# Split-precision (float32r) token embedding, and the residual carried in the PSUM accumulator of the expert output

A Trainium2 kernel in raw Bass, reviewed for correctness before it was run.

## The reference

~~~python
import numpy as np
import jax
import jax.numpy as jnp
def _softmax(x, axis=-1):
    return jax.nn.softmax(x, axis=axis)
def _gelu(x):
    return jax.nn.gelu(x, approximate=True)
def _silu(x):
    return jax.nn.silu(x)
def _sigmoid(x):
    return jax.nn.sigmoid(x)
def _layernorm(x, axis=-1, eps=1e-05):
    m = jnp.mean(x, axis=axis, keepdims=True)
    v = jnp.var(x, axis=axis, keepdims=True)
    return (x - m) / jnp.sqrt(v + eps)
def _scatter_add(tgt, idx, src, axis=0):
    return tgt.at[idx].add(src)
def _segment_sum(src, seg, n):
    return jax.ops.segment_sum(src, seg, n)
kernel_name = 'mk_vit_tower_d1_tok_img1024_r4_658b71'
def setup_inputs(seed: int=0):
    np.random.seed(seed)
    _w = jnp.asarray
    def _rec_inputs():
        import jax
        import jax.numpy as jnp
        _rk = jax.random.key(seed)
        x = 7.57192e-06 + 1.00007 * jax.random.normal(jax.random.fold_in(_rk, 1), (32, 3, 64, 64), jnp.float32)
        return x
    x = _rec_inputs()
    def _L0_tok_setup():
        import jax, jax.numpy as jnp
        import numpy as np
        IMG = 224
        PATCH = 16
        C_IN = 3
        D = 256
        B = 64
        PATCH_DIM = C_IN * PATCH * PATCH
        key = jax.random.key(seed)
        k1, k2, k3 = jax.random.split(key, 3)
        x = jax.random.normal(k1, (B, C_IN, IMG, IMG), dtype=jnp.float32)
        W = jax.random.normal(k2, (D, PATCH_DIM), dtype=jnp.float32) * (1.0 / np.sqrt(PATCH_DIM))
        b = jax.random.normal(k3, (D,), dtype=jnp.float32) * 0.02
        return {'x': x, 'W': W, 'b': b}
    _L0_tok_all = _L0_tok_setup()
    _L0_tok_in = {k: v for k, v in _L0_tok_all.items() if k in ('W', 'b')}
    del _L0_tok_all
    def _L0_attn_setup():
        import jax, jax.numpy as jnp
        import numpy as np
        EMB, HEADS, HIDDEN = (256, 16, 64)
        BS, N = (2, 512)
        key = jax.random.key(seed)
        ks = jax.random.split(key, 7)
        s_in = 1.0 / np.sqrt(EMB)
        s_u = 1.0 / np.sqrt(HEADS * HIDDEN)
        return {'x': jax.random.normal(ks[0], (BS, N, EMB), dtype=jnp.float32), 'w_q': jax.random.uniform(ks[1], (EMB, HEADS * HIDDEN), jnp.float32, -s_in, s_in), 'w_k': jax.random.uniform(ks[2], (EMB, HEADS * HIDDEN), jnp.float32, -s_in, s_in), 'w_v': jax.random.uniform(ks[3], (EMB, HEADS * HIDDEN), jnp.float32, -s_in, s_in), 'w_u': jax.random.uniform(ks[4], (HEADS * HIDDEN, EMB), jnp.float32, -s_u, s_u), 'b_u': jax.random.uniform(ks[5], (EMB,), jnp.float32, -s_u, s_u)}
    _L0_attn_all = _L0_attn_setup()
    _L0_attn_in = {k: v for k, v in _L0_attn_all.items() if k in ('w_q', 'w_k', 'w_v', 'w_u', 'b_u')}
    del _L0_attn_all
    def _L0_ffn_setup():
        import jax, jax.numpy as jnp
        import numpy as np
        H = 256
        E = 32
        I = 128
        TOP_K = 6
        IS = 256
        NORM_MIN = 1e-12
        B, S = (2, 256)
        key = jax.random.key(seed)
        ks = jax.random.split(key, 8)
        sc = 0.02
        return {'hidden_states': jax.random.normal(ks[0], (B, S, H), jnp.float32), 'router_weight': jax.random.normal(ks[1], (E, H), jnp.float32) * sc, 'e_score_bias': jnp.zeros((E,), jnp.float32), 'gate_up_proj': jax.random.normal(ks[2], (E, 2 * I, H), jnp.float32) * sc, 'down_proj': jax.random.normal(ks[3], (E, H, I), jnp.float32) * sc, 'shared_gate_w': jax.random.normal(ks[4], (IS, H), jnp.float32) * sc, 'shared_up_w': jax.random.normal(ks[5], (IS, H), jnp.float32) * sc, 'shared_down_w': jax.random.normal(ks[6], (H, IS), jnp.float32) * sc}
    _L0_ffn_all = _L0_ffn_setup()
    _L0_ffn_in = {k: v for k, v in _L0_ffn_all.items() if k in ('router_weight', 'e_score_bias', 'gate_up_proj', 'down_proj', 'shared_gate_w', 'shared_up_w', 'shared_down_w')}
    del _L0_ffn_all
    return {'x': x, 'L0_tok_W': _L0_tok_in['W'], 'L0_tok_b': _L0_tok_in['b'], 'L0_attn_w_q': _L0_attn_in['w_q'], 'L0_attn_w_k': _L0_attn_in['w_k'], 'L0_attn_w_v': _L0_attn_in['w_v'], 'L0_attn_w_u': _L0_attn_in['w_u'], 'L0_attn_b_u': _L0_attn_in['b_u'], 'L0_ffn_router_weight': _L0_ffn_in['router_weight'], 'L0_ffn_e_score_bias': _L0_ffn_in['e_score_bias'], 'L0_ffn_gate_up_proj': _L0_ffn_in['gate_up_proj'], 'L0_ffn_down_proj': _L0_ffn_in['down_proj'], 'L0_ffn_shared_gate_w': _L0_ffn_in['shared_gate_w'], 'L0_ffn_shared_up_w': _L0_ffn_in['shared_up_w'], 'L0_ffn_shared_down_w': _L0_ffn_in['shared_down_w']}
def reference(x, L0_tok_W, L0_tok_b, L0_attn_w_q, L0_attn_w_k, L0_attn_w_v, L0_attn_w_u, L0_attn_b_u, L0_ffn_router_weight, L0_ffn_e_score_bias, L0_ffn_gate_up_proj, L0_ffn_down_proj, L0_ffn_shared_gate_w, L0_ffn_shared_up_w, L0_ffn_shared_down_w):
    import jax
    import jax.numpy as jnp
    def _L0_tok_ref(x, W, b):
        import jax, jax.numpy as jnp
        import numpy as np
        IMG = 224
        PATCH = 16
        C_IN = 3
        D = 256
        B = 64
        PATCH_DIM = C_IN * PATCH * PATCH
        Bx, C, H, Wd = x.shape
        p = PATCH
        Hp, Wp = (H // p, Wd // p)
        patches = x.reshape(Bx, C, Hp, p, Wp, p).transpose(0, 2, 3, 1, 4, 5)
        patches = patches.reshape(Bx, -1, PATCH_DIM)
        return jnp.einsum('bnp,dp->bnd', patches, W) + b
    def _L0_attn_ref(x, w_q, w_k, w_v, w_u, b_u):
        import jax, jax.numpy as jnp
        import numpy as np
        EMB, HEADS, HIDDEN = (256, 16, 64)
        BS, N = (2, 512)
        bs, n, emb = x.shape
        h, hd = (HEADS, HIDDEN)
        q = (x @ w_q).reshape(bs, n, h, hd)
        k = (x @ w_k).reshape(bs, n, h, hd)
        v = (x @ w_v).reshape(bs, n, h, hd)
        scale = 1.0 / jnp.sqrt(jnp.asarray(hd, dtype=x.dtype))
        q = q * scale
        k = k * scale
        dot = jnp.einsum('bqhd,bkhd->bhqk', q, k)
        causal = jnp.tril(jnp.ones((n, n), dtype=bool))
        dot = jnp.where(causal, dot, jnp.asarray(-jnp.inf, dtype=dot.dtype))
        att = jax.nn.softmax(dot, axis=-1)
        out = jnp.einsum('bhqk,bkhd->bqhd', att, v).reshape(bs, n, h * hd)
        return out @ w_u + b_u
    def _L0_ffn_ref(hidden_states, router_weight, e_score_bias, gate_up_proj, down_proj, shared_gate_w, shared_up_w, shared_down_w):
        import jax, jax.numpy as jnp
        import numpy as np
        H = 256
        E = 32
        I = 128
        TOP_K = 6
        IS = 256
        NORM_MIN = 1e-12
        B, S = (2, 256)
        b, s, h = hidden_states.shape
        x = hidden_states.reshape(-1, h)
        T = x.shape[0]
        shared_out = jax.nn.silu(x @ shared_gate_w.T) * (x @ shared_up_w.T) @ shared_down_w.T
        xf = x.astype(jnp.float32)
        router_logits = xf @ router_weight.T
        routing_weights = jax.nn.softmax(router_logits, axis=-1)
        corrected = routing_weights + e_score_bias
        _, top_idx = jax.lax.top_k(corrected, TOP_K)
        top_w = jnp.take_along_axis(routing_weights, top_idx, axis=-1)
        top_w = top_w / jnp.clip(top_w.sum(axis=-1, keepdims=True), NORM_MIN)
        top_w = top_w.astype(x.dtype)
        combine = jnp.zeros((T, E), x.dtype).at[jnp.arange(T)[:, None], top_idx].add(top_w)
        gu = jnp.einsum('th,eih->tei', x, gate_up_proj)
        gate, up = jnp.split(gu, 2, axis=-1)
        hmid = jax.nn.silu(gate) * up
        y = jnp.einsum('tei,ehi->teh', hmid, down_proj)
        out = jnp.einsum('teh,te->th', y, combine) + shared_out
        return out.reshape(b, s, h)
    h = _L0_tok_ref(x, L0_tok_W, L0_tok_b)
    h = h + _L0_attn_ref(_layernorm(h, axis=-1), L0_attn_w_q, L0_attn_w_k, L0_attn_w_v, L0_attn_w_u, L0_attn_b_u)
    h = h + _L0_ffn_ref(_layernorm(h, axis=-1), L0_ffn_router_weight, L0_ffn_e_score_bias, L0_ffn_gate_up_proj, L0_ffn_down_proj, L0_ffn_shared_gate_w, L0_ffn_shared_up_w, L0_ffn_shared_down_w)
    return h
_drawn_inputs = setup_inputs
def setup_inputs(seed=0):
    import zlib
    import numpy as np
    out = dict(_drawn_inputs(seed))
    spreads = {'L0_ffn_e_score_bias': (0.0, 0.8)}
    factors = {'L0_attn_w_q': 8.0,
     'L0_attn_w_k': 8.0,
     'L0_attn_b_u': 3.118,
     'L0_ffn_router_weight': 8.0,
     'L0_ffn_gate_up_proj': 8.0,
     'L0_ffn_down_proj': 8.0,
     'L0_ffn_shared_gate_w': 3.419,
     'L0_ffn_shared_up_w': 3.426,
     'L0_ffn_shared_down_w': 3.409}
    for name, (base, spread) in spreads.items():
        noise = np.random.default_rng([zlib.crc32(name.encode()), seed]).standard_normal(out[name].shape)
        drawn = base * np.exp(spread * noise) if base else spread * noise
        out[name] = jnp.asarray(drawn.astype(out[name].dtype))
    for name, factor in factors.items():
        out[name] = (out[name] * factor).astype(out[name].dtype)
    return out
~~~

## The kernel before

This version passed the check below.

Parts that the change does not touch are left out, as marked.

~~~python
from contextlib import ExitStack
import concourse.bass as bass
from concourse import mybir
P = 128
F32 = mybir.dt.float32
F32R = mybir.dt.float32r
I32 = mybir.dt.int32
U32 = mybir.dt.uint32
ALU = mybir.AluOpType
ACT = mybir.ActivationFunctionType
AX_X = mybir.AxisListType.X
BANK = 512
BLOCK = 32
SEQ = 16
HEAD = 64
TOP_K = 6
LN_EPS = 1e-5
NORM_MIN = 1e-12
MASKED = -3.0e38
MASK_COPIES = 8
LIST = 36
CTL_N = LIST
C_IDENT = 0
C_MASK = C_IDENT + P
C_IOTA = C_MASK + MASK_COPIES * BLOCK
C_BEFORE = C_IOTA + TOP_K * 32
C_SLOT = C_BEFORE + 32
C_NUMBER = C_SLOT + LIST
C_ONE = C_NUMBER + 1
C_EPS = C_ONE + 1
C_COLS = C_EPS + 1
def vit_block(nc, xp_d, w_tok_d, b_tok_d, wq_d, wk_d, wv_d, wu_d, bu_d, router_d, ebias_d, experts_d,
              consts_d, out_d):
    KP = xp_d.shape[0]
    T = xp_d.shape[2]
    NT = T // P
    D = w_tok_d.shape[2]
    KD = D // P
    DA = wq_d.shape[2]
    NG = DA // P
    NITEM = experts_d.shape[0]
    E = router_d.shape[2]
    SHARED = NITEM - E
    EARLY = 2
    GU = KD * 2 * P
    ITEM = GU + D
    RAW = 4
    SCORE_SCALE = 1.0 / HEAD
    comb_d = nc.dram_tensor("combine_rows", [E, T], F32, kind="Internal").ap()
    with ExitStack() as ctx:
        def sb(name, shape, dt=F32):
            return ctx.enter_context(nc.sbuf_tensor(name, shape, dt))
        def sem(name):
            return ctx.enter_context(nc.semaphore(name))
        ps = [ctx.enter_context(nc.psum_tensor(f"bank{i}", [P, BANK], F32)) for i in range(2)]
        score_ps = [ctx.enter_context(nc.psum_tensor(f"score_ps{i}", [P, 2 * BANK], F32)) for i in range(2)]
        ps += [ctx.enter_context(nc.psum_tensor(f"bank{i}", [P, BANK], F32)) for i in range(6, 8)]
        banks = {0: score_ps[0][:, 0:BANK], 1: score_ps[0][:, BANK:2 * BANK],
                 2: score_ps[1][:, 0:BANK], 3: score_ps[1][:, BANK:2 * BANK],
                 4: ps[0][:, :], 5: ps[1][:, :], 6: ps[2][:, :], 7: ps[3][:, :]}
        consts = sb("consts", [P, C_COLS])
        ident = consts[:, C_IDENT:C_IDENT + P]
        mask8 = consts[:, C_MASK:C_MASK + MASK_COPIES * BLOCK].rearrange("p (a c) -> p a c", c=BLOCK)
        iota6 = consts[:, C_IOTA:C_IOTA + TOP_K * E]
        before = consts[0:E, C_BEFORE:C_BEFORE + E]
        slots = consts[0:E, C_SLOT:C_SLOT + LIST]
        number = consts[0:E, C_NUMBER:C_NUMBER + 1]
        one_col = consts[:, C_ONE:C_ONE + 1]
        eps_col = consts[:, C_EPS:C_EPS + 1]
        warm = sb("warm", [P, BANK], mybir.dt.bfloat16)
        b_tok = sb("b_tok", [1, D])
        one_row = sb("one_row", [1, P])
        b_u = sb("b_u", [P, D])
        e_bias = sb("e_bias", [P, E])
        xp = sb("xp", [P, KP * T])
        raw = xp[:, 0:RAW * ITEM].rearrange("p (r n) -> p r n", r=RAW)
        w_tok = sb("w_tok", [P, KP, D])
        stage = sb("stage", [P, 3 * KD * DA])
        stage3 = stage[:, :].rearrange("p (w k n) -> p w k n", w=3, k=KD)
        wu_raw = stage[:, 0:KD * DA].rearrange("p (g n) -> p g n", g=NG)
        tail = KD * DA
        comb_bc = stage[:, tail:tail + RAW * T].rearrange("p (r n) -> p r n", r=RAW)
# ... lines 83 to 91 left out
        hm_lo = w_lo[:, tail:tail + 2 * T].rearrange("p (r n) -> p r n", r=2)
        wu_hi = sb("wu_hi", [P, NG, D], F32R)
        wu_lo = sb("wu_lo", [P, NG, D], F32R)
        rt_raw = sb("rt_raw", [P, KD, E])
        rt_hi = sb("rt_hi", [P, KD, P], F32R)
# ... lines 97 to 106 left out
        k_t = sb("k_t", [P, 2, T])
        v_sb = sb("v_sb", [P, NT, DA])
        A8 = MASK_COPIES
        sc = sb("sc", [P, A8, BLOCK])
        pr = sb("pr", [P, 2, A8, BLOCK])
        mx = sb("mx", [P, A8])
        sm = sb("sm", [P, A8])
        ri = sb("ri", [P, A8])
        pn = sb("pn", [P, A8, BLOCK])
        p_t = sb("p_t", [P, 2, A8, P])
        o_hi = sb("o_hi", [P, NG, T], F32R)
        o_lo = sb("o_lo", [P, NG, T], F32R)
        rl = sb("rl", [P, NT, E])
        re_ = sb("re", [P, NT, E])
        rw = sb("rw", [P, NT, E])
        corr = sb("corr", [P, NT, E])
        top8 = sb("top8", [P, NT, 8])
        idx8 = sb("idx8", [P, NT, 8], U32)
        idxf = sb("idxf", [P, NT, 8])
        chosen = sb("chosen", [P, NT, E])
        picked = sb("picked", [P, NT, E])
        comb = sb("comb", [P, NT, E])
# ... lines 129 to 131 left out
        b8 = sb("b8", [1, 8])
        bi8 = sb("bi8", [1, 8], U32)
        bif = sb("bif", [1, 8])
        early_row = sb("early_row", [1, EARLY, E])
        early_col = sb("early_col", [E, EARLY])
        early_sel = sb("early_sel", [E, EARLY, P])
        late = sb("late", [E, 1])
        place = sb("place", [E, LIST])
        ctl = sb("ctl", [1, CTL_N + 1], I32)
        h2_t = v_sb[:, 0, 0:KD * T].rearrange("p (k n) -> p k n", k=KD)
        o_sb = v_sb[:, 1, 0:KD * T].rearrange("p (k n) -> p k n", k=KD)
        logits_t = v_sb[0:E, 2, 0:T]
        comb_t = v_sb[0:E, 2, T:2 * T]
        hit = v_sb[:, 3, 0:NT * TOP_K * E].rearrange("p (t k e) -> p t k e", t=NT, k=TOP_K)
        tok_in = [sem(f"tok_in{c}") for c in range(KP)]
        const_in = sem("const_in")
        bias_in = sem("bias_in")
        ebias_in = sem("ebias_in")
        small_in = sem("small_in")
        warm_ok = sem("warm_ok")
        rt_zero = sem("rt_zero")
        one_ok = sem("one_ok")
        early_ok = sem("early_ok")
        row_ok = sem("row_ok")
        col_mm = sem("col_mm")
        sel_ok = sem("sel_ok")
        lt_ok = sem("lt_ok")
        lt_mm = sem("lt_mm")
        cb_mm = sem("cb_mm")
        w_in = [sem(f"w_in{i}") for i in range(3)]
        wu_in = sem("wu_in")
        raw_in = [sem(f"raw_in{i}") for i in range(RAW)]
        cb_in = [sem(f"cb_in{i}") for i in range(RAW)]
        comb_out = sem("comb_out")
        tok_mm = sem("tok_mm")
        h_ready = sem("h_ready")
        var_ok = sem("var_ok")
# ... lines 169 to 202 left out
        comb_ok = sem("comb_ok")
        ct_mm = sem("ct_mm")
        cnt_mm = sem("cnt_mm")
        ct_ok = sem("ct_ok")
        act_ok = sem("act_ok")
        pos_mm = sem("pos_mm")
        place_ok = sem("place_ok")
        list_mm = sem("list_mm")
        ctl_ok = sem("ctl_ok")
        h2_ps = sem("h2_ps")
        h2_ok = sem("h2_ok")
        gu_hi_ok = sem("gu_hi_ok")
        gu_lo_ok = sem("gu_lo_ok")
        dn_hi_ok = sem("dn_hi_ok")
        dn_lo_ok = sem("dn_lo_ok")
        gate_mm = sem("gate_mm")
        up_mm = sem("up_mm")
        silu_ok = sem("silu_ok")
        gc_ok = sem("gc_ok")
        hm_ok = sem("hm_ok")
        hm_hi_ok = sem("hm_hi_ok")
        hm_lo_ok = sem("hm_lo_ok")
        down_mm = sem("down_mm")
        out_ok = sem("out_ok")
        stored = sem("stored")
        def gate_bank(j):
            return banks[0 if j % 2 == 0 else 6]
        def up_bank(j):
            return banks[1 if j % 2 == 0 else 7]
        U_BANK = [6, 7, 0, 1]
        X1_BANK = [4, 5, 6, 7]
        X2_BANK = [2, 3, 4, 5]
        PEEL = 4
        V_BANK = [0, 1, 2, 3]
        assert SHARED + EARLY == PEEL == RAW
        block = ctx.enter_context(nc.Block())
        @block.sync
        def _(sp):
            sp.dma_start(b_tok[:, :], b_tok_d).then_inc(bias_in, 16)
            sp.dma_start(e_bias[:, :], ebias_d.broadcast_to([P, E])).then_inc(ebias_in, 16)
            for c in range(KP):
                sp.dma_start(xp[:, c * T:(c + 1) * T], xp_d[c]).then_inc(tok_in[c], 16)
                sp.dma_start(w_tok[:, c, :], w_tok_d[c]).then_inc(tok_in[c], 16)
            for i, w in enumerate((wv_d, wq_d, wk_d)):
                sp.dma_start(stage3[:, i], w.rearrange("k p n -> p k n")).then_inc(w_in[i], 16)
                if i == 0:
                    sp.dma_start(consts[:, :], consts_d).then_inc(const_in, 16)
            sp.dma_start(b_u[:, :], bu_d.broadcast_to([P, D])).then_inc(small_in, 16)
            sp.dma_start(rt_raw[:, :, :], router_d.rearrange("k p n -> p k n")).then_inc(small_in, 16)
            sp.wait_ge(w_lo_ok[0], KD)
            sp.dma_start(wu_raw, wu_d.rearrange("g p n -> p g n")).then_inc(wu_in, 16)
            sp.wait_ge(tok_mm, NT)
            def load_weights(e, b):
                sp.dma_start(raw[:, b, :], experts_d[bass.ds(e, 1)].rearrange("e p n -> (e p) n")
                             ).then_inc(raw_in[b], 16)
            for j in range(SHARED):
                sp.dma_start(raw[:, j, :], experts_d[E + j]).then_inc(raw_in[j], 16)
            sp.wait_ge(early_ok, 1)
            for j in range(SHARED, PEEL):
                load_weights(sp.value_load(bi8[0:1, j - SHARED:j - SHARED + 1], min_val=0, max_val=E - 1), j)
            sp.wait_ge(ct_ok, 1)
            sp.dma_start(comb_d, comb_t[:, :]).then_inc(comb_out, 16)
            sp.wait_ge(ctl_ok, 1)
            n = sp.value_load(ctl[0:1, CTL_N:CTL_N + 1], min_val=TOP_K - EARLY, max_val=E)
            sp.wait_ge(comb_out, 16)
            with sp.Fori(PEEL, PEEL + E, RAW) as i:
                with sp.If(n > i + (-PEEL - 1)):
                    for b in range(RAW):
                        with sp.If(n > i + (b - PEEL - 1)):
                            sp.wait_ge(gu_lo_ok, i + (b - RAW + 1))
                            sp.wait_ge(dn_lo_ok, i + (b - RAW + 1))
                            e = sp.value_load(ctl[0:1, bass.ds(i + (b - PEEL), 1)], min_val=0, max_val=E - 1)
                            load_weights(e, b)
                            sp.wait_ge(hm_ok, i + (b - RAW + 1))
                            sp.dma_start(comb_bc[:, b, :], comb_d[bass.ds(e, 1), :].broadcast_to([P, T])
                                         ).then_inc(cb_in[b], 16)
                    sp.nop()
            for m in range(KD):
                sp.wait_ge(out_ok, m + 1)
                sp.dma_start(out_d[m], o_sb[:, m, :]).then_inc(stored, 16)
            sp.wait_ge(stored, 16 * KD)
        @block.tensor
        def _(pe):
            def keep_warm(count, bank):
                for _ in range(count):
                    pe.matmul(banks[bank], warm[:, 0:P], warm[:, :], start=True, stop=True)
            pe.wait_ge(warm_ok, 1)
            keep_warm(6, 7)
            pe.wait_ge(one_ok, 1)
            pe.wait_ge(bias_in, 16)
            for t in range(NT):
                pe.matmul(banks[t][:, 0:D], one_row[:, :], b_tok[:, :], start=True, stop=False)
            for c in range(KP):
                pe.wait_ge(tok_in[c], 32)
                for t in range(NT):
                    mm = pe.matmul(banks[t][:, 0:D], xp[:, c * T + t * P:c * T + (t + 1) * P],
                                   w_tok[:, c, :], start=False, stop=(c == KP - 1))
                    if c == KP - 1:
                        mm.then_inc(tok_mm, 1)
            def transpose_tile(nth, t, bank):
                pe.wait_ge(xn_ready, nth * NT + t + 1)
                for k in range(KD):
                    mm = pe.transpose(banks[bank][:, k * P:(k + 1) * P], xn[:, t, k * P:(k + 1) * P], ident)
                mm.then_inc(xt_ps, 1)
            def value_tile(t):
                pe.wait_ge(xt_hi_ok, t + 1)
                pe.wait_ge(xt_lo_ok, t + 1)
                for half in range(2):
# ... lines 311 to 316 left out
                    for i in range(3 * KD):
                        k, p = i // 3, i % 3
                        xs = (xt_hi, xt_hi, xt_lo)[p][:, k, t * P:(t + 1) * P]
                        ws = (w_hi3, w_lo3, w_hi3)[p][:, 0, k, cols]
                        mm = pe.matmul(banks[V_BANK[n_v % 4]], xs, ws, start=(i == 0), stop=(i == 3 * KD - 1))
                    mm.then_inc(v_mm, 1)
            pe.wait_ge(row_ok, 1)
            for i in range(EARLY):
                mm = pe.matmul(banks[7][0:E, i:i + 1], early_row[:, i, :], one_row[:, 0:1], start=True, stop=True)
            mm.then_inc(col_mm, 1)
            pe.wait_ge(const_in, 16)
            keep_warm(6, 6)
            transpose_tile(0, 0, X1_BANK[0])
# ... lines 330 to 338 left out
            def project(g, which, bank, done):
                cols = slice(g * P, (g + 1) * P)
                for i in range(3 * KD):
# ... lines 342 to 344 left out
                    mm = pe.matmul(banks[bank], ws, xs, start=(i == 0), stop=(i == 3 * KD - 1))
                mm.then_inc(done, 1)
            def scores(g):
                pe.wait_ge(q_ok, g + 1)
# ... lines 349 to 354 left out
                for t in range(NT):
                    for a in range(2):
                        rows = slice(HEAD * a, HEAD * (a + 1))
                        mm = pe.matmul(score_ps[g % 2][:, (a * NT + t) * P:(a * NT + t + 1) * P],
                                       q_t[rows, g % 2, t * P:(t + 1) * P],
                                       k_t[rows, g % 2, t * P:(t + 1) * P], start=True, stop=True)
                mm.then_inc(sc_mm, 1)
            def values(g):
                pe.wait_ge(pt_ok, g + 1)
# ... lines 364 to 367 left out
                for a in range(2):
                    for t in range(NT):
                        mm = pe.matmul(banks[4 + g % 2][HEAD * a:HEAD * (a + 1), t * P:(t + 1) * P],
                                       v_sb[:, t, (2 * g + a) * HEAD:(2 * g + a + 1) * HEAD],
                                       p_t[:, g % 2, a * NT + t, :], start=True, stop=True)
                mm.then_inc(pv_mm, 1)
            def output(g, tiles=range(NT)):
                pe.wait_ge(o_hi_ok, g + 1)
# ... lines 376 to 378 left out
                for t in tiles:
# ... lines 380 to 384 left out
                    if g == NG - 1:
                        mm.then_inc(u_mm, 1)
            pe.wait_ge(w_hi_ok, 2)
            pe.wait_ge(w_lo_ok[1], 1)
# ... lines 389 to 404 left out
                        output(g)
                if s >= 2:
                    values(s - 2)
            output(NG - 2)
            for t in range(NT):
                output(NG - 1, [t])
            pe.wait_ge(sc_out, NG)
            keep_warm(8, 3)
            pe.wait_ge(o_lo_ok, NG)
            for t in range(NT):
                transpose_tile(1, t, X2_BANK[t])
            pe.wait_ge(rt_hi_ok, 1)
            pe.wait_ge(rt_lo_ok, 1)
            pe.wait_ge(xt_hi_ok, 2 * NT)
            pe.wait_ge(xt_lo_ok, 2 * NT)
            for i in range(3 * KD):
                k, p = i // 3, i % 3
                mm = pe.matmul(banks[2], (rt_hi, rt_hi, rt_lo)[p][:, k, :], (xt_hi, xt_lo, xt_hi)[p][:, k, :],
                               start=(i == 0), stop=(i == 3 * KD - 1))
            mm.then_inc(rt_mm, 1)
            def half_item(j, b, half, bank, done):
                for i in range(3 * KD):
                    k, p = i // 3, i % 3
                    at = k * 2 * P + half * P
                    ws = (ex_hi, ex_hi, ex_lo)[p][:, b % 2, at:at + P]
                    xs = (xt_hi, xt_lo, xt_hi)[p][:, k, :]
                    mm = pe.matmul(bank, ws, xs, start=(i == 0), stop=(i == 3 * KD - 1))
                mm.then_inc(done, 1)
            def gate(j, b):
                pe.wait_ge(gu_hi_ok, j + 1)
                pe.wait_ge(gu_lo_ok, j + 1)
                if not (type(j) is int and j < 2):
                    pe.wait_ge(silu_ok, j - 1)
                half_item(j, b, 0, gate_bank(b), gate_mm)
            def up(j, b):
                if not (type(j) is int and j < 2):
                    pe.wait_ge(hm_ok, j - 1)
                half_item(j, b, 1, up_bank(b), up_mm)
            def down(j, b, first=False):
                pe.wait_ge(dn_hi_ok, j + 1)
                pe.wait_ge(dn_lo_ok, j + 1)
                pe.wait_ge(hm_hi_ok, j + 1)
                for p in range(3):
                    if p == 2:
                        pe.wait_ge(hm_lo_ok, j + 1)
                    for m in range(KD):
                        ws = (ex_hi, ex_lo, ex_hi)[p][:, b % 2, GU + m * P:GU + (m + 1) * P]
                        hs = (hm_hi, hm_hi, hm_lo)[p][:, b % 2, :]
                        mm = pe.matmul(banks[4 + m], ws, hs, start=(first and p == 0), stop=(p == 2),
                                       skip_group_check=True)
                mm.then_inc(down_mm, 1)
            gate(0, 0)
            pe.wait_ge(lt_ok, 1)
            for t in range(NT):
                mm = pe.transpose(banks[3][:, t * E:(t + 1) * E], logits_t[:, t * P:(t + 1) * P],
                                  consts[0:E, C_IDENT:C_IDENT + E])
            mm.then_inc(lt_mm, 1)
            up(0, 0)
            gate(1, 1)
            up(1, 1)
            down(0, 0, first=True)
            gate(2, 2)
            up(2, 2)
            pe.wait_ge(comb_ok, 1)
            for t in range(NT):
                mm = pe.transpose(banks[3][0:E, t * P:(t + 1) * P], comb[:, t, :], ident)
            mm.then_inc(ct_mm, 1)
            for t in range(NT):
                mm = pe.matmul(banks[2][0:E, 0:1], chosen[:, t, :], one_col, start=(t == 0), stop=(t == NT - 1))
            mm.then_inc(cnt_mm, 1)
            down(1, 1)
            pe.wait_ge(act_ok, 1)
            pe.matmul(banks[2][0:E, 1:2], before, active[:, :], start=True, stop=True).then_inc(pos_mm, 1)
            pe.wait_ge(ct_ok, 1)
            pe.matmul(banks[3], early_sel[:, 0, :], comb_t[:, :], start=True, stop=True).then_inc(cb_mm, 1)
            gate(3, 3)
            pe.wait_ge(place_ok, 1)
            pe.matmul(banks[2][0:1, 0:LIST], number, place[:, :], start=True, stop=True)
            pe.matmul(banks[2][0:1, CTL_N:CTL_N + 1], active[:, :], one_col[0:E, :], start=True,
                      stop=True).then_inc(list_mm, 1)
            up(3, 3)
            pe.wait_ge(ctl_ok, 1)
            pe.matmul(banks[2], early_sel[:, 1, :], comb_t[:, :], start=True, stop=True).then_inc(cb_mm, 1)
            n = pe.value_load(ctl[0:1, CTL_N:CTL_N + 1], min_val=TOP_K - EARLY, max_val=E)
            down(2, 2)
            pe.wait_ge(gc_ok, EARLY)
            for k in range(KD):
                for t in range(NT):
                    mm = pe.transpose(banks[2 + k][:, t * P:(t + 1) * P], h[:, t, k * P:(k + 1) * P], ident)
            mm.then_inc(h2_ps, 1)
            with pe.Fori(PEEL, PEEL + E, RAW) as i:
                with pe.If(n > i + (-PEEL - 1)):
                    for b in range(RAW):
                        with pe.If(n > i + (b - PEEL)):
                            gate(i + b, b)
                            up(i + b, b)
                        with pe.If(n > i + (b - PEEL - 1)):
                            down(i + (b - 1), (b - 1) % RAW)
                    pe.nop()
        @block.scalar
        def _(act):
            def split_hi(dst, src, done):
                nc.scalar.activation(dst, src, ACT.Copy).then_inc(done, 1)
            act.wait_ge(w_in[0], 16)
            for k in range(KD):
                split_hi(w_hi3[:, 0, k], stage3[:, 0, k], w_hi_v)
            act.wait_ge(const_in, 16)
            nc.scalar.activation(std[:, NT:NT + 1], eps_col, ACT.Sqrt)
            def root(nth, t):
                act.wait_ge(var_ok, nth * NT + t + 1)
                nc.scalar.activation(std[:, t:t + 1], mv[:, t, 1:2], ACT.Sqrt, bias=eps_col).then_inc(std_ok, 1)
            def xt_high(nth, t, bank):
                act.wait_ge(xt_ps, nth * NT + t + 1)
                src = banks[bank][:, 0:D].rearrange("p (k n) -> p k n", k=KD)
                split_hi(xt_hi[:, :, t * P:(t + 1) * P], src, xt_hi_ok)
            def h_copy(t):
                act.wait_ge(xn_ready, t + 1)
                nc.scalar.activation(h[:, t, :], banks[t][:, 0:D], ACT.Copy).then_inc(h_ready, 1)
            root(0, 0)
            root(0, 1)
# ... lines 525 to 535 left out
            def v_copy(t):
                act.wait_ge(v_mm, 2 * t + 1)
                nc.scalar.activation(v_sb[:, t, 0:BANK], banks[V_BANK[(2 * t) % 4]], ACT.Copy).then_inc(v_ok_a, 1)
            v_copy(0)
            act.wait_ge(w_in[2], 16)
# ... lines 541 to 550 left out
            for s in range(NG + 2):
                if s < NG:
                    if s >= 2:
                        act.wait_ge(sc_mm, s - 1)
                    act.wait_ge(q_mm, s + 1)
                    nc.scalar.activation(q_t[:, s % 2, :], banks[6], ACT.Copy).then_inc(q_ok, 1)
                    act.wait_ge(k_mm, s + 1)
                    nc.scalar.activation(k_t[:, s % 2, :], banks[7], ACT.Copy).then_inc(k_ok, 1)
                if 1 <= s <= NG:
                    g = s - 1
# ... lines 561 to 572 left out
            def down_high(j, b):
                if not (type(j) is int and j < 2):
                    act.wait_ge(down_mm, j - 1)
                split_hi(ex_hi[:, b % 2, GU:ITEM], raw[:, b, GU:ITEM], dn_hi_ok)
            def silu(j, b):
# ... lines 578 to 581 left out
            def h_high(j, b):
                act.wait_ge(hm_ok, j + 1)
                if not (type(j) is int and j < 2):
                    act.wait_ge(down_mm, j - 1)
                split_hi(hm_hi[:, b % 2, :], h_mid[:, b % 2, :], hm_hi_ok)
            act.wait_ge(v_mm, 2 * NT)
# ... lines 588 to 596 left out
            act.wait_ge(rt_mm, 1)
            nc.scalar.activation(logits_t[:, :], banks[2][0:E, :], ACT.Copy).then_inc(lt_ok, 1)
            act.wait_ge(rt_sub, 1)
            nc.scalar.activation(re_[:, :, :], rl[:, :, :], ACT.Exp).then_inc(rt_exp, 1)
# ... lines 601 to 610 left out
            act.wait_ge(ctl_ok, 1)
            n = act.value_load(ctl[0:1, CTL_N:CTL_N + 1], min_val=TOP_K - EARLY, max_val=E)
            with act.Fori(PEEL, PEEL + E, RAW) as i:
                with act.If(n > i + (-PEEL - 1)):
                    for b in range(RAW):
                        with act.If(n > i + (b - PEEL - 1)):
                            gate_up_high(i + b, b)
                            silu(i + (b - 1), (b - 1) % RAW)
                            h_high(i + (b - 1), (b - 1) % RAW)
                            down_high(i + b, b)
                    act.nop()
        @block.gpsimd
        def _(pool):
            pool.memset(p_t[:, :, :, :], 0.0).then_inc(pt_zero, 1)
            def split_lo(dst, src, hi, done):
                pool.tensor_tensor(dst, src, hi.bitcast(F32), ALU.subtract).then_inc(done, 1)
            for w in (rt_hi, rt_lo):
                ins = pool.memset(w[:, :, :].bitcast(F32), 0.0)
            ins.then_inc(rt_zero, 1)
            pool.wait_ge(w_hi_v, 1)
            split_lo(w_lo3[:, 0, 0], stage3[:, 0, 0], w_hi3[:, 0, 0], w_lo_ok[0])
# ... lines 632 to 636 left out
            for t in range(NT):
                pool.wait_ge(h_ready, t + 1)
                pool.tensor_tensor(h[:, t, :], h[:, t, :], b_u[:, :], ALU.add).then_inc(hb_ok, 1)
            for g in range(NG):
                pool.wait_ge(wu_hi_ok, g + 1)
                split_lo(wu_lo[:, g, :], wu_raw[:, g, :], wu_hi[:, g, :], wu_lo_ok)
            def item_low(j, b):
                pool.wait_ge(gu_hi_ok, j + 1)
# ... lines 645 to 658 left out
        def _(dve):
            steps = [0]
            def done(ins):
                steps[0] += 1
                ins.then_inc(step, 1)
            def settle():
                dve.wait_ge(step, steps[0])
            def tt(out, a, b, op):
                return dve.tensor_tensor(out, a, b, op)
            dve.memset(warm[:, :], 0.0).then_inc(warm_ok, 1)
            dve.memset(one_row[:, :], 1.0).then_inc(one_ok, 1)
            dve.wait_ge(ebias_in, 16)
            done(dve.max(b8[:, :], e_bias[0:1, :]))
            settle()
            dve.max_index(bi8[:, :], b8[:, :], e_bias[0:1, :]).then_inc(early_ok, 1)
            dve.wait_ge(early_ok, 1)
            done(dve.tensor_copy(bif[:, :], bi8[:, :]))
            dve.wait_ge(w_hi_v, KD)
            tt(w_lo3[:, 0, 1], stage3[:, 0, 1], w_hi3[:, 0, 1].bitcast(F32), ALU.subtract).then_inc(w_lo_ok[0], 1)
            dve.wait_ge(const_in, 16)
            settle()
            for i in range(EARLY):
                ins = dve.tensor_scalar(early_row[:, i, :], iota6[0:1, 0:E], bif[:, i:i + 1], None, ALU.is_equal)
            ins.then_inc(row_ok, 1)
            def statistics(nth, t, src):
                done(dve.bn_stats(stats[:, t, :], src))
                settle()
                dve.bn_aggr(mv[:, t, :], stats[:, t, :]).then_inc(var_ok, 1)
            def normalise(nth, t, src):
                dve.wait_ge(std_ok, nth * NT + t + 1)
                done(dve.reciprocal(rstd[:, t:t + 1], std[:, t:t + 1]))
                settle()
                dve.tensor_scalar(xn[:, t, :], src, mv[:, t, 0:1], rstd[:, t:t + 1],
                                  ALU.subtract, ALU.mult).then_inc(xn_ready, 1)
            def xt_low(nth, t, bank):
                dve.wait_ge(xt_hi_ok, nth * NT + t + 1)
                cols = slice(t * P, (t + 1) * P)
                src = banks[bank][:, 0:D].rearrange("p (k n) -> p k n", k=KD)
                tt(xt_lo[:, :, cols], src, xt_hi[:, :, cols].bitcast(F32), ALU.subtract).then_inc(xt_lo_ok, 1)
            def stats1(t):
                dve.wait_ge(tok_mm, t + 1)
                statistics(0, t, banks[t][:, 0:D])
            def norm1(t):
# ... lines 702 to 720 left out
            def v_copy(t):
                dve.wait_ge(v_mm, 2 * t + 2)
                dve.tensor_copy(v_sb[:, t, BANK:2 * BANK], banks[V_BANK[(2 * t + 1) % 4]]).then_inc(v_ok_v, 1)
            xt_low(0, 2, X1_BANK[2])
            v_copy(0)
            xt_low(0, 3, X1_BANK[3])
            v_copy(1)
            dve.wait_ge(w_hi_ok, 2)
            tt(w_lo3[:, 2], stage3[:, 2], w_hi3[:, 2].bitcast(F32), ALU.subtract).then_inc(w_lo_ok[2], 1)
            for t in range(2, NT):
                v_copy(t)
            def o_low(g):
                dve.wait_ge(o_hi_ok, g + 1)
                tt(o_lo[:, g, :], banks[4 + g % 2], o_hi[:, g, :].bitcast(F32), ALU.subtract).then_inc(o_lo_ok, 1)
            dve.wait_ge(const_in, 16)
            dve.wait_ge(pt_zero, 1)
            for g in range(NG):
# ... lines 738 to 750 left out
                tt(sc[:, :, :], sc[:, :, :], mx[:, :].unsqueeze(2).broadcast_to([P, A8, BLOCK]),
                   ALU.subtract).then_inc(sc_sub, 1)
                if g >= 2:
                    o_low(g - 2)
                dve.wait_ge(pr_ok, g + 1)
                done(dve.tensor_reduce(sm[:, :], pr[:, g % 2], AX_X, ALU.add))
                settle()
                done(dve.reciprocal(ri[:, :], sm[:, :]))
                settle()
                done(tt(pn[:, :, :], pr[:, g % 2], ri[:, :].unsqueeze(2).broadcast_to([P, A8, BLOCK]), ALU.mult))
                settle()
                if g >= 2:
                    dve.wait_ge(pv_mm, g - 1)
                for r in range(P // BLOCK):
                    part = slice(r * BLOCK, (r + 1) * BLOCK)
                    ins = dve.transpose(p_t[part, g % 2, :, part], pn[part])
                ins.then_inc(pt_ok, 1)
            o_low(NG - 2)
            o_low(NG - 1)
            def stats2(t):
                dve.wait_ge(u_mm, t + 1)
                dve.wait_ge(hb_ok, t + 1)
                done(tt(h[:, t, :], banks[U_BANK[t]][:, 0:D], h[:, t, :], ALU.add))
                settle()
                statistics(1, t, h[:, t, :])
            def norm2(t):
                normalise(1, t, h[:, t, :])
            stats2(0)
            stats2(1)
            norm2(0)
            stats2(2)
            norm2(1)
            xt_low(1, 0, X2_BANK[0])
            stats2(3)
            norm2(2)
            xt_low(1, 1, X2_BANK[1])
            norm2(3)
            xt_low(1, 2, X2_BANK[2])
            xt_low(1, 3, X2_BANK[3])
            def h_make(j, b, row=None):
                dve.wait_ge(silu_ok, j + 1)
                act_g = gate_act[:, b % 2, :]
                if row is not None:
                    tt(act_g, act_g, row, ALU.mult).then_inc(gc_ok, 1)
                    dve.wait_ge(gc_ok, j - SHARED + 1)
                dve.wait_ge(up_mm, j + 1)
                if not (type(j) is int and j < 2):
                    dve.wait_ge(hm_hi_ok, j - 1)
                    dve.wait_ge(hm_lo_ok, j - 1)
                tt(h_mid[:, b % 2, :], up_bank(b), act_g, ALU.mult).then_inc(hm_ok, 1)
            def h_low(j, b):
                if not (type(j) is int and j < 2):
                    dve.wait_ge(down_mm, j - 1)
                dve.wait_ge(hm_hi_ok, j + 1)
                tt(hm_lo[:, b % 2, :], h_mid[:, b % 2, :], hm_hi[:, b % 2, :].bitcast(F32),
                   ALU.subtract).then_inc(hm_lo_ok, 1)
            def over_experts(x):
                return x.unsqueeze(2).broadcast_to([P, NT, E])
# ... lines 809 to 811 left out
            settle()
            tt(rl[:, :, :], logits, over_experts(r4[:, 0, :]), ALU.subtract).then_inc(rt_sub, 1)
            dve.wait_ge(rt_exp, 1)
            done(dve.tensor_reduce(r4[:, 1, :], re_[:, :, :], AX_X, ALU.add))
# ... lines 816 to 846 left out
            settle()
            tt(comb[:, :, :], picked[:, :, :], over_experts(r4[:, 5, :]), ALU.mult).then_inc(comb_ok, 1)
            h_make(1, 1)
            dve.wait_ge(ct_mm, 1)
# ... lines 851 to 856 left out
            dve.wait_ge(act_ok, 1)
            settle()
            dve.tensor_scalar(place[:, :], slots, pos[:, :], active[:, :], ALU.is_equal,
                              ALU.mult).then_inc(place_ok, 1)
            dve.wait_ge(cb_mm, 1)
            h_make(2, 2, banks[3])
            dve.wait_ge(list_mm, 1)
            dve.tensor_copy(ctl[:, :], banks[2][0:1, 0:CTL_N + 1]).then_inc(ctl_ok, 1)
            h_low(2, 2)
            dve.wait_ge(ctl_ok, 1)
            n = dve.value_load(ctl[0:1, CTL_N:CTL_N + 1], min_val=TOP_K - EARLY, max_val=E)
            dve.wait_ge(cb_mm, 2)
            h_make(3, 3, banks[2])
            h_low(3, 3)
            dve.wait_ge(h2_ps, 1)
            for k in range(KD):
                done(dve.tensor_copy(h2_t[:, k, :], banks[2 + k]))
            settle()
            with dve.Fori(PEEL, PEEL + E, RAW) as i:
                with dve.If(n > i + (-PEEL)):
                    for b in range(RAW):
                        with dve.If(n > i + (b - PEEL)):
                            dve.wait_ge(cb_in[b], 4 * i)
                            h_make(i + b, b, comb_bc[:, b, :])
                            h_low(i + b, b)
                    dve.nop()
            dve.wait_ge(down_mm, n + PEEL)
            for m in range(KD):
                tt(o_sb[:, m, :], banks[4 + m], h2_t[:, m, :], ALU.add).then_inc(out_ok, 1)
def _constants():
    import numpy as np
    c = np.zeros((P, C_COLS), np.float32)
    c[:, C_IDENT:C_IDENT + P] = np.eye(P, dtype=np.float32)
    row = np.arange(P)[:, None] % BLOCK
    col = np.arange(BLOCK)[None, :]
    seen = (row // SEQ == col // SEQ) & (col <= row)
    c[:, C_MASK:C_MASK + MASK_COPIES * BLOCK] = np.tile(np.where(seen, 0.0, MASKED), (1, MASK_COPIES))
    c[:, C_IOTA:C_IOTA + TOP_K * 32] = np.tile(np.arange(32), TOP_K)[None]
# ... lines 895 to 900 left out
def kernel(x, L0_tok_W, L0_tok_b, L0_attn_w_q, L0_attn_w_k, L0_attn_w_v, L0_attn_w_u, L0_attn_b_u,
# ... lines 902 to 914 left out
    d = L0_tok_W.shape[0]
    def item(gate_up, down):
        n = gate_up.shape[0]
        gu = gate_up.transpose(0, 2, 1).reshape(n, d // P, P, 2 * P).transpose(0, 2, 1, 3).reshape(n, P, -1)
# ... lines 919 to 940 left out
    args = [nc.dram_tensor(k, a.shape, F32, kind="ExternalInput").ap() for k, a in arrays.items()]
    out = nc.dram_tensor("out_t", (d // P, P, patches.shape[0]), F32, kind="ExternalOutput").ap()
# ... lines 943 to 947 left out
~~~

## The change

The patch embedding moves from plain fp32 matmuls to three float32r passes over high and low parts. The parts are split on ScalarE and VectorE and kept in space that `o_hi`, `o_lo`, `wu_hi` and `wu_lo` use only later. The second residual is no longer transposed late, copied to SBUF and added at the end. Identity matmuls place it transposed in banks 4 and 5 before the experts run, every `down` accumulates onto it, and ScalarE and VectorE each copy out one half of the result.

~~~diff
--- before.py
+++ after.py
@@ -68,9 +68,12 @@
         one_col = consts[:, C_ONE:C_ONE + 1]
         eps_col = consts[:, C_EPS:C_EPS + 1]
         warm = sb("warm", [P, BANK], mybir.dt.bfloat16)
         b_tok = sb("b_tok", [1, D])
+        b_hi = sb("b_hi", [1, D], F32R)
+        b_lo = sb("b_lo", [1, D], F32R)
         one_row = sb("one_row", [1, P])
+        one_r = sb("one_r", [1, P], F32R)
         b_u = sb("b_u", [P, D])
         e_bias = sb("e_bias", [P, E])
         xp = sb("xp", [P, KP * T])
         raw = xp[:, 0:RAW * ITEM].rearrange("p (r n) -> p r n", r=RAW)
@@ -115,8 +118,13 @@
         pn = sb("pn", [P, A8, BLOCK])
         p_t = sb("p_t", [P, 2, A8, P])
         o_hi = sb("o_hi", [P, NG, T], F32R)
         o_lo = sb("o_lo", [P, NG, T], F32R)
+        xp_hi = o_hi[:, :, :].rearrange("p g n -> p (g n)")[:, 0:KP * T].rearrange("p (c n) -> p c n", c=KP)
+        xp_lo = o_lo[:, :, :].rearrange("p g n -> p (g n)")[:, 0:KP * T].rearrange("p (c n) -> p c n", c=KP)
+        wt_hi = wu_hi[:, 0:KP, :]
+        wt_lo = wu_lo[:, 0:KP, :]
+        xp3 = xp[:, :].rearrange("p (c n) -> p c n", c=KP)
         rl = sb("rl", [P, NT, E])
         re_ = sb("re", [P, NT, E])
         rw = sb("rw", [P, NT, E])
         corr = sb("corr", [P, NT, E])
@@ -137,9 +145,8 @@
         early_sel = sb("early_sel", [E, EARLY, P])
         late = sb("late", [E, 1])
         place = sb("place", [E, LIST])
         ctl = sb("ctl", [1, CTL_N + 1], I32)
-        h2_t = v_sb[:, 0, 0:KD * T].rearrange("p (k n) -> p k n", k=KD)
         o_sb = v_sb[:, 1, 0:KD * T].rearrange("p (k n) -> p k n", k=KD)
         logits_t = v_sb[0:E, 2, 0:T]
         comb_t = v_sb[0:E, 2, T:2 * T]
         hit = v_sb[:, 3, 0:NT * TOP_K * E].rearrange("p (t k e) -> p t k e", t=NT, k=TOP_K)
@@ -150,8 +157,12 @@
         small_in = sem("small_in")
         warm_ok = sem("warm_ok")
         rt_zero = sem("rt_zero")
         one_ok = sem("one_ok")
+        b_hi_ok = sem("b_hi_ok")
+        b_lo_ok = sem("b_lo_ok")
+        tok_hi_ok = sem("tok_hi_ok")
+        tok_lo_ok = sem("tok_lo_ok")
         early_ok = sem("early_ok")
         row_ok = sem("row_ok")
         col_mm = sem("col_mm")
         sel_ok = sem("sel_ok")
@@ -208,9 +219,8 @@
         pos_mm = sem("pos_mm")
         place_ok = sem("place_ok")
         list_mm = sem("list_mm")
         ctl_ok = sem("ctl_ok")
-        h2_ps = sem("h2_ps")
         h2_ok = sem("h2_ok")
         gu_hi_ok = sem("gu_hi_ok")
         gu_lo_ok = sem("gu_lo_ok")
         dn_hi_ok = sem("dn_hi_ok")
@@ -223,16 +233,17 @@
         hm_hi_ok = sem("hm_hi_ok")
         hm_lo_ok = sem("hm_lo_ok")
         down_mm = sem("down_mm")
         out_ok = sem("out_ok")
+        out_last_ok = sem("out_last_ok")
         stored = sem("stored")
         def gate_bank(j):
             return banks[0 if j % 2 == 0 else 6]
         def up_bank(j):
             return banks[1 if j % 2 == 0 else 7]
         U_BANK = [6, 7, 0, 1]
         X1_BANK = [4, 5, 6, 7]
-        X2_BANK = [2, 3, 4, 5]
+        X2_BANK = [2, 3, 6, 7]
         PEEL = 4
         V_BANK = [0, 1, 2, 3]
         assert SHARED + EARLY == PEEL == RAW
         block = ctx.enter_context(nc.Block())
@@ -242,17 +253,16 @@
             sp.dma_start(e_bias[:, :], ebias_d.broadcast_to([P, E])).then_inc(ebias_in, 16)
             for c in range(KP):
                 sp.dma_start(xp[:, c * T:(c + 1) * T], xp_d[c]).then_inc(tok_in[c], 16)
                 sp.dma_start(w_tok[:, c, :], w_tok_d[c]).then_inc(tok_in[c], 16)
+            sp.dma_start(consts[:, :], consts_d).then_inc(const_in, 16)
             for i, w in enumerate((wv_d, wq_d, wk_d)):
                 sp.dma_start(stage3[:, i], w.rearrange("k p n -> p k n")).then_inc(w_in[i], 16)
-                if i == 0:
-                    sp.dma_start(consts[:, :], consts_d).then_inc(const_in, 16)
             sp.dma_start(b_u[:, :], bu_d.broadcast_to([P, D])).then_inc(small_in, 16)
             sp.dma_start(rt_raw[:, :, :], router_d.rearrange("k p n -> p k n")).then_inc(small_in, 16)
             sp.wait_ge(w_lo_ok[0], KD)
             sp.dma_start(wu_raw, wu_d.rearrange("g p n -> p g n")).then_inc(wu_in, 16)
-            sp.wait_ge(tok_mm, NT)
+            sp.wait_ge(tok_lo_ok, 2 * KP)
             def load_weights(e, b):
                 sp.dma_start(raw[:, b, :], experts_d[bass.ds(e, 1)].rearrange("e p n -> (e p) n")
                              ).then_inc(raw_in[b], 16)
             for j in range(SHARED):
@@ -276,30 +286,41 @@
                             sp.wait_ge(hm_ok, i + (b - RAW + 1))
                             sp.dma_start(comb_bc[:, b, :], comb_d[bass.ds(e, 1), :].broadcast_to([P, T])
                                          ).then_inc(cb_in[b], 16)
                     sp.nop()
-            for m in range(KD):
-                sp.wait_ge(out_ok, m + 1)
-                sp.dma_start(out_d[m], o_sb[:, m, :]).then_inc(stored, 16)
+            sp.wait_ge(out_ok, 1)
+            sp.dma_start(out_d[0], o_sb[:, 0, :]).then_inc(stored, 16)
+            sp.wait_ge(out_last_ok, 1)
+            sp.dma_start(out_d[1], o_sb[:, 1, :]).then_inc(stored, 16)
             sp.wait_ge(stored, 16 * KD)
         @block.tensor
         def _(pe):
             def keep_warm(count, bank):
                 for _ in range(count):
                     pe.matmul(banks[bank], warm[:, 0:P], warm[:, :], start=True, stop=True)
             pe.wait_ge(warm_ok, 1)
-            keep_warm(6, 7)
-            pe.wait_ge(one_ok, 1)
-            pe.wait_ge(bias_in, 16)
-            for t in range(NT):
-                pe.matmul(banks[t][:, 0:D], one_row[:, :], b_tok[:, :], start=True, stop=False)
+            keep_warm(4, 7)
+            pe.wait_ge(b_hi_ok, 1)
+            pe.wait_ge(one_ok, 2)
+            for t in range(NT):
+                pe.matmul(banks[t][:, 0:D], one_r[:, :], b_hi[:, :], start=True, stop=False)
+            pe.wait_ge(b_lo_ok, 1)
+            for t in range(NT):
+                pe.matmul(banks[t][:, 0:D], one_r[:, :], b_lo[:, :], start=False, stop=False)
+            keep_warm(2, 7)
             for c in range(KP):
-                pe.wait_ge(tok_in[c], 32)
-                for t in range(NT):
-                    mm = pe.matmul(banks[t][:, 0:D], xp[:, c * T + t * P:c * T + (t + 1) * P],
-                                   w_tok[:, c, :], start=False, stop=(c == KP - 1))
-                    if c == KP - 1:
-                        mm.then_inc(tok_mm, 1)
+                pe.wait_ge(tok_hi_ok, 2 * c + 2)
+                for p in range(3):
+                    if p == 1:
+                        pe.wait_ge(tok_lo_ok, 2 * c + 1)
+                    if p == 2:
+                        pe.wait_ge(tok_lo_ok, 2 * c + 2)
+                    for t in range(NT):
+                        mm = pe.matmul(banks[t][:, 0:D], (xp_hi, xp_hi, xp_lo)[p][:, c, t * P:(t + 1) * P],
+                                       (wt_hi, wt_lo, wt_hi)[p][:, c, :], start=False,
+                                       stop=(c == KP - 1 and p == 2))
+                        if c == KP - 1 and p == 2:
+                            mm.then_inc(tok_mm, 1)
             def transpose_tile(nth, t, bank):
                 pe.wait_ge(xn_ready, nth * NT + t + 1)
                 for k in range(KD):
                     mm = pe.transpose(banks[bank][:, k * P:(k + 1) * P], xn[:, t, k * P:(k + 1) * P], ident)
@@ -410,10 +431,21 @@
                 output(NG - 1, [t])
             pe.wait_ge(sc_out, NG)
             keep_warm(8, 3)
             pe.wait_ge(o_lo_ok, NG)
-            for t in range(NT):
-                transpose_tile(1, t, X2_BANK[t])
+            def add_residual(t):
+                pe.wait_ge(h2_ok, t + 1)
+                for k in range(KD):
+                    pe.matmul(banks[4 + k][:, t * P:(t + 1) * P], h[:, t, k * P:(k + 1) * P], ident,
+                              start=True, stop=False, skip_group_check=True)
+            add_residual(0)
+            transpose_tile(1, 0, X2_BANK[0])
+            add_residual(1)
+            transpose_tile(1, 1, X2_BANK[1])
+            add_residual(2)
+            transpose_tile(1, 2, X2_BANK[2])
+            add_residual(3)
+            transpose_tile(1, 3, X2_BANK[3])
             pe.wait_ge(rt_hi_ok, 1)
             pe.wait_ge(rt_lo_ok, 1)
             pe.wait_ge(xt_hi_ok, 2 * NT)
             pe.wait_ge(xt_lo_ok, 2 * NT)
@@ -439,9 +471,9 @@
             def up(j, b):
                 if not (type(j) is int and j < 2):
                     pe.wait_ge(hm_ok, j - 1)
                 half_item(j, b, 1, up_bank(b), up_mm)
-            def down(j, b, first=False):
+            def down(j, b):
                 pe.wait_ge(dn_hi_ok, j + 1)
                 pe.wait_ge(dn_lo_ok, j + 1)
                 pe.wait_ge(hm_hi_ok, j + 1)
                 for p in range(3):
@@ -449,9 +481,9 @@
                         pe.wait_ge(hm_lo_ok, j + 1)
                     for m in range(KD):
                         ws = (ex_hi, ex_lo, ex_hi)[p][:, b % 2, GU + m * P:GU + (m + 1) * P]
                         hs = (hm_hi, hm_hi, hm_lo)[p][:, b % 2, :]
-                        mm = pe.matmul(banks[4 + m], ws, hs, start=(first and p == 0), stop=(p == 2),
+                        mm = pe.matmul(banks[4 + m], ws, hs, start=False, stop=(p == 2),
                                        skip_group_check=True)
                 mm.then_inc(down_mm, 1)
             gate(0, 0)
             pe.wait_ge(lt_ok, 1)
@@ -461,9 +493,9 @@
             mm.then_inc(lt_mm, 1)
             up(0, 0)
             gate(1, 1)
             up(1, 1)
-            down(0, 0, first=True)
+            down(0, 0)
             gate(2, 2)
             up(2, 2)
             pe.wait_ge(comb_ok, 1)
             for t in range(NT):
@@ -486,13 +518,8 @@
             pe.wait_ge(ctl_ok, 1)
             pe.matmul(banks[2], early_sel[:, 1, :], comb_t[:, :], start=True, stop=True).then_inc(cb_mm, 1)
             n = pe.value_load(ctl[0:1, CTL_N:CTL_N + 1], min_val=TOP_K - EARLY, max_val=E)
             down(2, 2)
-            pe.wait_ge(gc_ok, EARLY)
-            for k in range(KD):
-                for t in range(NT):
-                    mm = pe.transpose(banks[2 + k][:, t * P:(t + 1) * P], h[:, t, k * P:(k + 1) * P], ident)
-            mm.then_inc(h2_ps, 1)
             with pe.Fori(PEEL, PEEL + E, RAW) as i:
                 with pe.If(n > i + (-PEEL - 1)):
                     for b in range(RAW):
                         with pe.If(n > i + (b - PEEL)):
@@ -504,8 +531,16 @@
         @block.scalar
         def _(act):
             def split_hi(dst, src, done):
                 nc.scalar.activation(dst, src, ACT.Copy).then_inc(done, 1)
+            act.wait_ge(bias_in, 16)
+            split_hi(b_hi[:, :], b_tok[:, :], b_hi_ok)
+            act.wait_ge(one_ok, 1)
+            split_hi(one_r[:, :], one_row[:, :], one_ok)
+            for c in range(KP):
+                act.wait_ge(tok_in[c], 32)
+                split_hi(wt_hi[:, c, :], w_tok[:, c, :], tok_hi_ok)
+                split_hi(xp_hi[:, c, :], xp3[:, c, :], tok_hi_ok)
             act.wait_ge(w_in[0], 16)
             for k in range(KD):
                 split_hi(w_hi3[:, 0, k], stage3[:, 0, k], w_hi_v)
             act.wait_ge(const_in, 16)
@@ -618,8 +653,10 @@
                             silu(i + (b - 1), (b - 1) % RAW)
                             h_high(i + (b - 1), (b - 1) % RAW)
                             down_high(i + b, b)
                     act.nop()
+            act.wait_ge(down_mm, n + PEEL)
+            nc.scalar.activation(o_sb[:, 1, :], banks[5], ACT.Copy).then_inc(out_last_ok, 1)
         @block.gpsimd
         def _(pool):
             pool.memset(p_t[:, :, :, :], 0.0).then_inc(pt_zero, 1)
             def split_lo(dst, src, hi, done):
@@ -672,8 +709,15 @@
             settle()
             dve.max_index(bi8[:, :], b8[:, :], e_bias[0:1, :]).then_inc(early_ok, 1)
             dve.wait_ge(early_ok, 1)
             done(dve.tensor_copy(bif[:, :], bi8[:, :]))
+            dve.wait_ge(b_hi_ok, 1)
+            tt(b_lo[:, :], b_tok[:, :], b_hi[:, :].bitcast(F32), ALU.subtract).then_inc(b_lo_ok, 1)
+            for c in range(KP):
+                dve.wait_ge(tok_hi_ok, 2 * c + 1)
+                tt(wt_lo[:, c, :], w_tok[:, c, :], wt_hi[:, c, :].bitcast(F32), ALU.subtract).then_inc(tok_lo_ok, 1)
+                dve.wait_ge(tok_hi_ok, 2 * c + 2)
+                tt(xp_lo[:, c, :], xp3[:, c, :], xp_hi[:, c, :].bitcast(F32), ALU.subtract).then_inc(tok_lo_ok, 1)
             dve.wait_ge(w_hi_v, KD)
             tt(w_lo3[:, 0, 1], stage3[:, 0, 1], w_hi3[:, 0, 1].bitcast(F32), ALU.subtract).then_inc(w_lo_ok[0], 1)
             dve.wait_ge(const_in, 16)
             settle()
@@ -769,10 +813,10 @@
             o_low(NG - 1)
             def stats2(t):
                 dve.wait_ge(u_mm, t + 1)
                 dve.wait_ge(hb_ok, t + 1)
-                done(tt(h[:, t, :], banks[U_BANK[t]][:, 0:D], h[:, t, :], ALU.add))
-                settle()
+                tt(h[:, t, :], banks[U_BANK[t]][:, 0:D], h[:, t, :], ALU.add).then_inc(h2_ok, 1)
+                dve.wait_ge(h2_ok, t + 1)
                 statistics(1, t, h[:, t, :])
             def norm2(t):
                 normalise(1, t, h[:, t, :])
             stats2(0)
@@ -867,12 +911,8 @@
             n = dve.value_load(ctl[0:1, CTL_N:CTL_N + 1], min_val=TOP_K - EARLY, max_val=E)
             dve.wait_ge(cb_mm, 2)
             h_make(3, 3, banks[2])
             h_low(3, 3)
-            dve.wait_ge(h2_ps, 1)
-            for k in range(KD):
-                done(dve.tensor_copy(h2_t[:, k, :], banks[2 + k]))
-            settle()
             with dve.Fori(PEEL, PEEL + E, RAW) as i:
                 with dve.If(n > i + (-PEEL)):
                     for b in range(RAW):
                         with dve.If(n > i + (b - PEEL)):
@@ -880,10 +920,9 @@
                             h_make(i + b, b, comb_bc[:, b, :])
                             h_low(i + b, b)
                     dve.nop()
             dve.wait_ge(down_mm, n + PEEL)
-            for m in range(KD):
-                tt(o_sb[:, m, :], banks[4 + m], h2_t[:, m, :], ALU.add).then_inc(out_ok, 1)
+            dve.tensor_copy(o_sb[:, 0, :], banks[4]).then_inc(out_ok, 1)
 def _constants():
     import numpy as np
     c = np.zeros((P, C_COLS), np.float32)
     c[:, C_IDENT:C_IDENT + P] = np.eye(P, dtype=np.float32)
~~~

## The check

The check is the build for the chip, then a run in the instruction-level simulator with its race detector on. The run must end, and the outputs must be finite and agree with the reference within bounds. The ways it can end:

A. it passes
B. a data race: two accesses to the same memory (SBUF, PSUM or DRAM) that nothing orders, a PSUM bank conflict among them
C. a semaphore race: a wait that different increments can meet, or an increment or clear that is not ordered with a wait and can change what the wait sees
D. deadlock or hang: instructions wait on each other for ever, whether the build finds the cycle, the simulator stops, or the run times out
E. NaN or inf turns up in an output or on the way
F. wrong values: finite, but they differ from the reference by more than the check allows
G. a read of memory that was never written or still holds another tile's data, or an access out of bounds
H. the build refuses the kernel: no space, an operand or instruction that the hardware rules do not allow, or a check of the builder such as low-precision accumulation
I. the chip stops the program with an error

## The review, before the run

**Residual in banks 4 and 5 (least trusted).** `add_residual(t)` issues, for each k, a matmul into `banks[4 + k][:, t * P:(t + 1) * P]` with `start=True, stop=False, skip_group_check=True`. All four tiles share one 2 KiB bank per k and cover all 128 partitions.

The Trainium skill's PSUM page says that a `first_mm` matmul clears the written-bits of the whole bank on the quadrants it writes, not only of its own columns. The data stay in place. A later matmul without the flag adds where the bit is set and overwrites where it is clear.

Tracing bank 4:
- t=0 clears the bank and sets columns 0–127.
- t=1 clears the bank and sets only 128–255.
- t=2 leaves only 256–383 set.
- t=3 leaves only 384–511 set.

`down(0, 0)` then writes all 512 columns with `start=False`. Columns 384–511 accumulate onto h. Columns 0–383 are overwritten by the first expert product, so h is lost for tokens 0–383. Bank 5 behaves the same way.

The old `down(0, 0, first=True)` started the full bank once, and h was added from `h2_t`. Nothing adds h after the new accumulation: `dve.tensor_copy(o_sb[:, 0, :], banks[4])` and ScalarE's Copy of `banks[5]` only evacuate. h is of order one, so three quarters of the output would be finite and far off. `skip_group_check=True` silences the check that would object to a second open group in the bank. Setting start only at t=0 would be right, since later tiles would find clear bits and overwrite.

**Other uses of banks.**
- `pe.wait_ge(o_lo_ok, NG)` puts all attention reads of banks 4 and 5 before `add_residual`.
- `X2_BANK` now uses 6 and 7, which `U_BANK[0]` and `U_BANK[1]` used. `transpose_tile(1, 2, ...)` waits for `norm2(2)`, which follows `stats2(0)` and `stats2(1)` on VectorE.
- Before gate(1) and up(1) reuse 6 and 7, PE waits for `xt_hi_ok` and `xt_lo_ok` at 2·NT.

**Token semaphores.**
- `tok_hi_ok` comes from ScalarE alone, weight then patches, so chunk c gives 2c+1 and 2c+2. `tok_lo_ok` comes from VectorE alone in the same order. The PE waits match passes 0, 1 and 2.
- `one_ok` has two producers. ScalarE waits for 1 before adding its own, so only the memset can meet that wait. PE waits for the total, 2.
- `b_lo` follows `b_hi_ok`, and ScalarE waits for `bias_in` first.

**Aliases.**
- `xp_hi` takes 6·512 = 3072 of `o_hi`'s 4096 columns. `wt_hi` takes six of eight `wu_hi` slices.
- `o_hi` and `o_lo` are rewritten after waits on PE work that follows the token matmuls.
- The `wu_hi` writes are not shown. `wu_lo` follows `wu_hi_ok`, and that split needs the later `wu_in` load.
- `raw` overwrites `xp` only after `sp.wait_ge(tok_lo_ok, 2 * KP)`. That covers VectorE's reads, and ScalarE's through `tok_hi_ok`. PE no longer reads `xp`.

**Order and deadlock.** `h2_ok` rises once per `stats2(t)`, in order. `add_residual(t)` needs nothing later than `transpose_tile(1, t)` already needed. `xt_low(1, 0)` needs only the first transpose, so there is no cycle. ScalarE's new early work waits only for input DMAs and VectorE's first memsets.

**Tail.** The `down` calls total n+4, and both evacuating engines wait for `n + PEEL`. They read different banks. The stores wait for `out_ok` and `out_last_ok` separately, and `stored` reaches 32.

**Space and operands.** Three new tensors add 2560 bytes per partition. The estimated total is about 207 KiB of the 208 KiB usable, tight but fitting. Both operands of each new split matmul are float32r. The identity matmul is fp32 on both sides, and its [d, token] layout matches `down`.

**Numerics of the embedding.** hi·hi + hi·lo + lo·hi is the scheme the kernel already uses elsewhere. The bias enters as both parts.

Chances: A 11%, B 3%, C 1%, D 1%, E 1%, F 78%, G 1%, H 3%, I 1%.

Forecast: F.

## The result

The version gave wrong values.

~~~text
output 0 (32, 16, 256): relative error 1.392e-01 (under 2e-2 is asked for); farthest at (9, 12, 158): -3.8583438396453857 for 1.7855679988861084
~~~

## The repair

A later version passed the same check. Against the failing version:

~~~diff
--- before.py
+++ after.py
@@ -430,19 +430,19 @@
             for t in range(NT):
                 output(NG - 1, [t])
             pe.wait_ge(sc_out, NG)
             keep_warm(8, 3)
             pe.wait_ge(o_lo_ok, NG)
             def add_residual(t):
                 pe.wait_ge(h2_ok, t + 1)
                 for k in range(KD):
                     pe.matmul(banks[4 + k][:, t * P:(t + 1) * P], h[:, t, k * P:(k + 1) * P], ident,
-                              start=True, stop=False, skip_group_check=True)
+                              start=(t == 0), stop=False, skip_group_check=True)
             add_residual(0)
             transpose_tile(1, 0, X2_BANK[0])
             add_residual(1)
             transpose_tile(1, 1, X2_BANK[1])
             add_residual(2)
             transpose_tile(1, 2, X2_BANK[2])
             add_residual(3)
             transpose_tile(1, 3, X2_BANK[3])
             pe.wait_ge(rt_hi_ok, 1)
~~~

## Why

**The fault.** `add_residual(t)` is called four times. Each call runs one matmul per k into a quarter of a bank:

`pe.matmul(banks[4 + k][:, t * P:(t + 1) * P], h[:, t, k * P:(k + 1) * P], ident, start=True, stop=False, skip_group_check=True)`

The four quarters of a bank lie in the same partitions and the same 2 KiB. A matmul with `start=True` clears the written-bits of the whole bank on the quadrants it writes, then sets the bits of its own columns. It leaves the other columns' data in place. The Trainium skill's PSUM page states this.

In bank 4, and likewise in bank 5, the bits evolve as follows:

- After t=0 only columns 0–127 are set.
- After t=1 only columns 128–255 are set.
- After t=2 only columns 256–383 are set.
- After t=3 only columns 384–511 are set.

All four quarters then hold h as data, but only the last is marked as written. The next writer of these banks is `down(0, 0)`, whose matmuls now carry `start=False`. On columns 384–511 its first pass adds to h. On columns 0–383 the bit is clear, so that pass overwrites h and sets the bit. Every later pass and every later expert then accumulates onto a sum without the residual.

The end of the kernel only evacuates, with `dve.tensor_copy(o_sb[:, 0, :], banks[4])` and ScalarE's Copy of `banks[5]`. Nothing adds h again. Tokens 0–383 leave without their residual, and tokens 384–511 are whole.

**The message.** With 16 tokens per image (`SEQ = 16`), element (9, 12, 158) is token 9·16 + 12 = 156 and feature 158. Token 156 lies in the tile t=1, columns 128–255. Feature 158 lies in k=1, bank 5. That place is among the lost ones. The values are finite, as the fault predicts.

**The repair.** One expression changes: `start=True` becomes `start=(t == 0)`. The two matmuls at t=0 clear the bits of one bank each, among them any that earlier attention work in banks 4 and 5 left set. The matmuls for t=1 to 3 then find their columns clear, so they overwrite the stale data and set their bits without touching the other quarters. All 512 columns are marked when `down(0, 0)` arrives, and it accumulates everywhere.

This cures the values and does not merely quiet a check. `skip_group_check=True` stays as it was. The rest of the change is the same in the passing version: the split of the token embedding, the moved `X2_BANK`, the semaphores, the shared space and the two-engine evacuation. None of it needed altering for the check to pass.

**What stays open.** The message gives one element and one overall error. It does not show that errors are confined to tokens 0–383. It does not print h at the farthest element either, so whether the whole difference of about 5.64 there is the missing residual is not settled. That is large for an embedding of order one, and a contribution from another source, such as a changed expert choice, cannot be ruled out from these lines. The norm behind the 1.392e-01 is not shown.

## On a chip

Yes: with these flags the chip should lose the same residual and raise no error for it; the failing version was not run on a chip here. This rests on the skill's PSUM page, which reports, as measured on trn2, that a second start in one bank and quadrant clears the first group's bits, so that the first group's next matmul without the flag overwrites its partial sum.

## The review in hindsight

The review forecast F and named the cause. The deciding step was to trace the bits tile by tile, "t=3 leaves only 384–511 set", and then ask what `down(0, 0)` with `start=False` does to each quarter. It also checked that no later line adds h again, which turned a cleared bit into a wrong output. The fix it proposed, start only at t=0, is the repair that was made.

It read `skip_group_check=True` as a check being silenced.

One weak point is the space estimate of "about 207 KiB". Several tensor declarations are left out above, so a reader cannot verify that figure. It did not bear on the forecast.

## What to carry to other kernels

When a kernel seeds a PSUM bank in several column slices and later matmuls accumulate over the whole bank, write down which columns have their written-bit set after each seeding matmul. Unless a VectorE memset first sets the region to 0.0 and none of these matmuls carries `start=True` (trn2), the first of them into each bank and quadrant has to carry it, and no later one may while it or a matmul after it still has to accumulate onto what earlier ones wrote. After such a start the later slices, if their columns are disjoint from the earlier ones, find clear bits and overwrite by themselves. Starting every slice does no such harm where no matmul afterwards accumulates onto an earlier slice, as with transposes that are simply read out, so look again when a start flag is moved from the accumulating matmul to the seeding ones.
